# Round boundaries and the last round of the two-phase pipeline: clearing of the class sums, first class mask, distance and alpha steps, and the carried convolution are rescheduled

A Trainium2 kernel in raw Bass, reviewed for correctness before it was run.

## The reference

~~~python
import numpy as np
import jax
import jax.numpy as jnp
def _softmax(x, axis=-1):
    return jax.nn.softmax(x, axis=axis)
def _gelu(x):
    return jax.nn.gelu(x, approximate=True)
def _silu(x):
    return jax.nn.silu(x)
def _sigmoid(x):
    return jax.nn.sigmoid(x)
def _layernorm(x, axis=-1, eps=1e-5):
    m = jnp.mean(x, axis=axis, keepdims=True)
    v = jnp.var(x, axis=axis, keepdims=True)
    return (x - m) / jnp.sqrt(v + eps)
def _scatter_add(tgt, idx, src, axis=0):
    return tgt.at[idx].add(src)
def _segment_sum(src, seg, n):
    return jax.ops.segment_sum(src, seg, n)
kernel_name = 'mk_conv_seq_d1_conv_nchw256_db4037'
def setup_inputs(seed: int = 0):
    np.random.seed(seed)
    _w = jnp.asarray
    def _rec_inputs():
        import jax
        import jax.numpy as jnp
        _gk = jax.random.key(seed)
        x = -7.109e-05 + 0.9999 * jax.random.normal(jax.random.fold_in(_gk, 1), (16, 256, 128, 128), jnp.float32)
        return x
    x = _rec_inputs()
    def _L0_conv_setup():
        import jax, jax.numpy as jnp
        import numpy as np
        EPS = 1e-12
        NUM_CLASSES = 80
        def _l2_normalize(x, axis):
            n = jnp.sqrt(jnp.sum(x * x, axis=axis, keepdims=True))
            return x / jnp.maximum(n, EPS)
        key = jax.random.key(seed)
        k1, k2, k3, k4 = jax.random.split(key, 4)
        B, C, H, W = (16, 256, 128, 128)
        N = NUM_CLASSES
        features = jax.random.normal(k1, (B, C, H, W), dtype=jnp.float32)
        centroids = jax.random.normal(k2, (N, C), dtype=jnp.float32)
        fc_w = jax.random.normal(k3, (C, C, 1, 1), dtype=jnp.float32) * 0.02
        fc_b = jax.random.normal(k4, (C,), dtype=jnp.float32) * 0.01
        return {'features': features, 'centroids': centroids, 'fc_w': fc_w, 'fc_b': fc_b}
    _L0_conv_all = _L0_conv_setup()
    _L0_conv_in = {k: v for k, v in _L0_conv_all.items() if k in ('centroids', 'fc_w', 'fc_b', )}
    del _L0_conv_all
    return {
        "x": x,
        "L0_conv_centroids": _L0_conv_in["centroids"],
        "L0_conv_fc_w": _L0_conv_in["fc_w"],
        "L0_conv_fc_b": _L0_conv_in["fc_b"],
    }
def reference(x, L0_conv_centroids, L0_conv_fc_w, L0_conv_fc_b):
    import jax
    import jax.numpy as jnp
    def _L0_conv_ref(features, centroids, fc_w, fc_b):
        import jax, jax.numpy as jnp
        import numpy as np
        EPS = 1e-12
        NUM_CLASSES = 80
        def _l2_normalize(x, axis):
            n = jnp.sqrt(jnp.sum(x * x, axis=axis, keepdims=True))
            return x / jnp.maximum(n, EPS)
        N = centroids.shape[0]
        sim = jnp.einsum('bchw,nc->bnhw', _l2_normalize(features, axis=1), _l2_normalize(centroids, axis=1))
        idx = jnp.argmax(sim, axis=1)
        mask = jax.nn.one_hot(idx, N, axis=1, dtype=features.dtype)
        sum_x = jnp.einsum('bnhw,bchw->bnc', mask, features)
        count = jnp.sum(mask, axis=(2, 3))[:, :, None]
        cent = sum_x / jnp.maximum(count, 1.0)
        delta = jnp.einsum('bnhw,bnc->bchw', mask, cent) - features
        alpha = jnp.exp(-jnp.mean(jnp.square(delta), axis=1, keepdims=True))
        x = features + alpha * delta
        out = jnp.einsum('bchw,oc->bohw', x, fc_w[:, :, 0, 0]) + fc_b[None, :, None, None]
        return jax.nn.relu(out)
    def _gn(v, G=32, eps=1e-5):
        B_, C_, H_, W_ = v.shape
        g = v.reshape(B_, G, C_ // G, H_, W_)
        m = jnp.mean(g, axis=(2, 3, 4), keepdims=True)
        s = jnp.var(g, axis=(2, 3, 4), keepdims=True)
        return ((g - m) / jnp.sqrt(s + eps)).reshape(v.shape)
    def _ln_c(v, eps=1e-6):
        m = jnp.mean(v, axis=1, keepdims=True)
        s = jnp.var(v, axis=1, keepdims=True)
        return (v - m) / jnp.sqrt(s + eps)
    def _ln_t(v, eps=1e-5):
        m = jnp.mean(v, axis=-1, keepdims=True)
        s = jnp.var(v, axis=-1, keepdims=True)
        return (v - m) / jnp.sqrt(s + eps)
    def _to_tokens(v):
        B_, C_, H_, W_ = v.shape
        return v.reshape(B_, C_, H_ * W_).transpose(0, 2, 1)
    def _from_tokens(t, like):
        B_, C_, H_, W_ = like.shape
        return t.transpose(0, 2, 1).reshape(B_, C_, H_, W_)
    x = _L0_conv_ref(x, L0_conv_centroids, L0_conv_fc_w, L0_conv_fc_b)
    return x
_drawn_inputs = setup_inputs
def setup_inputs(seed=0):
    import zlib
    import numpy as np
    out = dict(_drawn_inputs(seed))
    spreads = {}
    factors = {}
    for name, (base, spread) in spreads.items():
        noise = np.random.default_rng([zlib.crc32(name.encode()), seed]).standard_normal(out[name].shape)
        drawn = base * np.exp(spread * noise) if base else spread * noise
        out[name] = jnp.asarray(drawn.astype(out[name].dtype))
    for name, factor in factors.items():
        out[name] = (out[name] * factor).astype(out[name].dtype)
    return out
~~~

## The kernel before

This version passed the check below.

~~~python
from contextlib import ExitStack
import concourse.bass as bass
from concourse import mybir
FP32 = mybir.dt.float32
FP32R = mybir.dt.float32r
BF16 = mybir.dt.bfloat16
I32 = mybir.dt.int32
ALU = mybir.AluOpType
ACT = mybir.ActivationFunctionType
AX_X = mybir.AxisListType.X
EPS = 1e-12
def centre_smoothing_conv_kernel(nc, x, centroids, fc_w, fc_b, out):
    B, C, H, W = x.shape
    N = centroids.shape[0]
    O = fc_w.shape[0]
    P = 128
    KC = C // P
    OC = O // P
    PIX = 512
    T = PIX // P
    BLOCKS = H * W // PIX
    U = 4
    GROUPS = BLOCKS // U
    CX = C + 2
    x_v = x.rearrange("b (k p) h w -> b p k (h w)", p=P)
    out_v = out.rearrange("b (k p) h w -> b p k (h w)", p=P)
    ctx = ExitStack()
    with ctx:
        def sb(name, shape, dt=FP32):
            return ctx.enter_context(nc.sbuf_tensor(name, shape, dt))
        def pb(name, shape, dt=FP32):
            return ctx.enter_context(nc.psum_tensor(name, shape, dt))
        def sem(name):
            return ctx.enter_context(nc.semaphore(name))
        image = sb("image", [P, BLOCKS, KC, PIX])
        stage = sb("stage", [P, U, KC, PIX])
        ranks = sb("ranks", [P, BLOCKS, T])
        x_hi = sb("x_hi", [P, 2, T, CX], FP32R)
        x_lo = sb("x_lo", [P, 2, T, C], FP32R)
        mask = sb("mask", [P, 2, T, N], FP32R)
        mask16 = sb("mask16", [P, T, N], BF16)
        tied = sb("tied", [P, T, N], BF16)
        rank = tied
        order = sb("order", [P, T, N], BF16)
        best = sb("best", [P, T])
        best_rank = sb("best_rank", [P, T])
        mask_t = sb("mask_t", [N, PIX], FP32R)
        delta = sb("delta", [P, KC, PIX])
        square = sb("square", [P, KC, PIX])
        sq_sum = square[:, 0]
        alpha = square[:, 1]
        moved = sb("moved", [P, KC, PIX])
        moved_hi = sb("moved_hi", [P, KC, PIX], FP32R)
        moved_lo = sb("moved_lo", [P, KC, PIX], FP32R)
        result = sb("result", [P, 2, OC, PIX])
        centre = square[0:N, 0, 0:C]
        centre_hi = sb("centre_hi", [N, C], FP32R)
        centre_lo = sb("centre_lo", [N, C], FP32R)
        count = sb("count", [N, 2])
        class_t = sb("class_t", [P, KC, N])
        w_hi = sb("w_hi", [P, KC, O], FP32R)
        w_lo = sb("w_lo", [P, KC, O], FP32R)
        bias = sb("bias", [P, OC])
        zeros = sb("zeros", [P, CX], BF16)
        ones = sb("ones", [P, P])
        ident = sb("ident", [P, P])
        ident16 = sb("ident16", [P, P], BF16)
        norm = sb("norm", [N, 6])
        cent_in = moved[0:N, 1, 0:C]
        cent_sq = square[0:N, 0, 0:C]
        w_in = delta[:, :, 0:C]
        order_i = moved[:, 0, 0:T * N].bitcast(I32)
        sim_ps = pb("sim_ps", [P, T, N])
        xt_ps = [pb(f"xt_ps{n}", [P, T // 2, C]) for n in range(2)]
        sum_ps = pb("sum_ps", [N, CX])
        centre_ps = [pb(f"centre_ps{n}", [P, PIX]) for n in range(KC)]
        dist_ps = centre_ps[0]
        conv_ps = [pb(f"conv_ps{n}", [P, PIX]) for n in range(OC)]
        mt_ps = conv_ps[1][:, 0:PIX // 2].bitcast(BF16)
        s_const = sem("s_const")
        s_in = sem("s_in")
        s_setup_act = sem("s_setup_act")
        s_setup_dve = sem("s_setup_dve")
        s_setup_pe = sem("s_setup_pe")
        s_load = [sem(f"s_load{n}") for n in range(U)]
        s_copy = [sem(f"s_copy{n}") for n in range(U)]
        s_store = [sem(f"s_store{n}") for n in range(2)]
        s_sim = sem("s_sim")
        s_xt = sem("s_xt")
        s_best = sem("s_best")
        s_kept = sem("s_kept")
        s_mask = sem("s_mask")
        s_mask16 = sem("s_mask16")
        s_hi = sem("s_hi")
        s_lo = sem("s_lo")
        s_sum = sem("s_sum")
        s_cchain = sem("s_cchain")
        s_centre = sem("s_centre")
        s_mt = sem("s_mt")
        s_mtc = sem("s_mtc")
        s_cpix = sem("s_cpix")
        s_delta = sem("s_delta")
        s_square = sem("s_square")
        s_sqsum = sem("s_sqsum")
        s_dist = sem("s_dist")
        s_alpha = sem("s_alpha")
        s_scaled = sem("s_scaled")
        s_scaled1 = sem("s_scaled1")
        s_moved = sem("s_moved")
        s_moved_hi = sem("s_moved_hi")
        s_moved_lo = sem("s_moved_lo")
        s_conv = sem("s_conv")
        s_result = sem("s_result")
        block = ctx.enter_context(nc.Block())
        def rounds(eng, group, finish, begin=lambda b1: None):
            def rest_of_round(b1, b2):
                with eng.Fori(1, GROUPS) as j:
                    group(b1, b2, j, False, False)
                finish(b1, b2)
            begin(0)
            group(0, None, 0, True, False)
            rest_of_round(0, None)
            begin(1)
            group(1, 0, 0, True, False)
            rest_of_round(1, 0)
            with eng.Fori(2, B) as b:
                begin(b)
                group(b, b - 1, 0, True, True)
                rest_of_round(b, b - 1)
            group(None, B - 1, 0, True, True)
            rest_of_round(None, B - 1)
        def start(eng, *counters):
            for counter in counters:
                eng.sem_inc(counter, 1)
        def done(n):
            return n + 1
        def landed(n):
            return (n + 1) * 16
        def nth(b, j, u):
            return b * BLOCKS + j * U + u
        def place(j, u):
            return bass.ds(j * U + u, 1)
        @block.sync
        def _(sp):
            for counter in (*s_load, *s_copy, *s_store):
                sp.sem_inc(counter, 16)
            sp.dma_start(cent_in, centroids).then_inc(s_in, 16)
            sp.dma_start(w_in, fc_w.rearrange("(k p) c h w -> p k (c h w)", p=P)).then_inc(s_in, 16)
            sp.dma_start(bias[:, :], fc_b.rearrange("(k p) -> p k", p=P),
                         allow_slow_non_contiguous=True).then_inc(s_in, 16)
            with sp.Fori(0, B) as b:
                with sp.Fori(0, GROUPS) as j:
                    for u in range(U):
                        sp.wait_ge(s_copy[u], landed(b * GROUPS + j))
                        sp.dma_start(stage[:, u], x_v[b, :, :, bass.ds((j * U + u) * PIX, PIX)]
                                     ).then_inc(s_load[u], 16)
        @block.gpsimd
        def _(pool):
            start(pool, s_scaled1, s_moved_lo)
            nc.gpsimd.memset(ident[:, :], 0.0).then_inc(s_const, 1)
            pool.wait_ge(s_const, 1)
            nc.gpsimd.affine_select(out=ident[:, :], in_=ident[:, :], compare_op=ALU.not_equal, fill=1.0, base=0,
                                    pattern=[[-1, P]], channel_multiplier=1).then_inc(s_const, 1)
            nc.gpsimd.iota(order_i, pattern=[[0, T], [-1, N]], base=N,
                           channel_multiplier=0).then_inc(s_const, 1)
            pool.wait_ge(s_const, 3)
            nc.gpsimd.tensor_copy(ident16[:, :], ident[:, :]).then_inc(s_const, 1)
            nc.gpsimd.tensor_copy(order[:, :, :].rearrange("p t n -> p (t n)"), order_i).then_inc(s_const, 1)
            nc.gpsimd.memset(ones[:, :], 1.0).then_inc(s_const, 1)
            nc.gpsimd.memset(zeros[:, :], 0.0).then_inc(s_const, 1)
            nc.gpsimd.memset(x_hi[:, :, :, C:CX].bitcast(FP32), 1.0).then_inc(s_const, 1)
            def move(n):
                pool.wait_ge(s_alpha, done(n + 1))
                nc.gpsimd.tensor_tensor(delta[:, 1], delta[:, 1], alpha, ALU.mult).then_inc(s_scaled1, 1)
                for k in range(KC):
                    pool.wait_ge(s_moved_hi, done(n * KC + k + 1))
                    nc.gpsimd.tensor_tensor(moved_lo[:, k], moved[:, k], moved_hi[:, k].bitcast(FP32),
                                            ALU.subtract).then_inc(s_moved_lo, 1)
            def group(b1, b2, j, first, carried):
                for u in range(U):
                    if b2 is not None and not (first and u == 0):
                        move(nth(b2, j, u) - 1)
            def finish(b1, b2):
                if b2 is not None:
                    move(nth(b2, GROUPS, -1))
            rounds(pool, group, finish)
        @block.scalar
        def _(act):
            start(act, s_hi, s_mtc, s_square, s_alpha, s_moved_hi, s_result)
            act.wait_ge(s_in, 48)
            nc.scalar.activation(cent_sq, cent_in, ACT.Square, accum_out=norm[:, 0:1]).then_inc(s_setup_act, 1)
            act.wait_ge(s_setup_act, 1)
            nc.scalar.activation(norm[:, 1:2], norm[:, 0:1], ACT.Sqrt).then_inc(s_setup_act, 1)
            nc.scalar.activation(norm[:, 4:5], norm[:, 0:1], ACT.Exp, scale=-1.0)
            for k in range(KC):
                act.wait_ge(s_setup_pe, k + 1)
                nc.scalar.activation(w_hi[:, k, :], conv_ps[k][:, 0:O], ACT.Copy).then_inc(s_setup_act, 1)
            def weigh(n):
                act.wait_ge(s_dist, done(n + 1))
                nc.scalar.activation(alpha, dist_ps[:, :], ACT.Exp, scale=-1.0 / C).then_inc(s_alpha, 1)
            def upper(n):
                for k in range(KC):
                    act.wait_ge(s_moved, done(n * KC + k + 1))
                    nc.scalar.activation(moved_hi[:, k], moved[:, k], ACT.Copy).then_inc(s_moved_hi, 1)
            def upper_x(g, u, n):
                act.wait_ge(s_xt, done(2 * g + n + 1))
                nc.scalar.activation(x_hi[:, u % 2, 2 * n:2 * n + 2, 0:C], xt_ps[n][:, :, :], ACT.Copy).then_inc(s_hi, 1)
            def convolved(b2, j, u):
                n = nth(b2, j, u)
                slot = u % 2
                act.wait_ge(s_store[slot], landed(b2 * (BLOCKS // 2) + j * (U // 2) + u // 2))
                for m, o in enumerate(reversed(range(OC))):
                    act.wait_ge(s_conv, done(n * OC + m + 1))
                    nc.scalar.activation(result[:, slot, o], conv_ps[o][:, :], ACT.Relu,
                                         bias=bias[:, o:o + 1]).then_inc(s_result, 1)
                act.wait_ge(s_result, done((n + 1) * OC))
                act.dma_start(out_v[b2, :, :, bass.ds((j * U + u) * PIX, PIX)], result[:, slot]
                              ).then_inc(s_store[slot], 16)
            def keep(j, u):
                act.dma_start(image[:, place(j, u)].rearrange("p a k n -> p (a k n)"),
                              stage[:, u % U].rearrange("p k n -> p (k n)")).then_inc(s_copy[u % U], 16)
            def group(b1, b2, j, first, carried):
                for u in range(U):
                    behind = not (first and u == 0)
                    if b1 is not None:
                        g = nth(b1, j, u)
                    if b2 is None:
                        upper_x(g, u, 0)
                        upper_x(g, u, 1)
                        keep(j, u)
                        continue
                    h = nth(b2, j, u)
                    if behind:
                        weigh(h - 1)
                    act.wait_ge(s_mt, done(h + 1))
                    nc.scalar.activation(mask_t[:, :], mt_ps[0:N, :], ACT.Copy).then_inc(s_mtc, 1)
                    if behind:
                        upper(h - 1)
                    if b1 is not None:
                        upper_x(g, u, 0)
                        upper_x(g, u, 1)
                        if behind:
                            keep(j, u - 1)
                    if carried and u == 0:
                        convolved(b2 - 1, GROUPS, -1)
                    for k in range(KC):
                        act.wait_ge(s_delta, done(h * KC + k + 1))
                        nc.scalar.activation(square[:, k], delta[:, k], ACT.Square).then_inc(s_square, 1)
                    if behind:
                        convolved(b2, j, u - 1)
            def finish(b1, b2):
                if b2 is not None:
                    weigh(nth(b2, GROUPS, -1))
                    upper(nth(b2, GROUPS, -1))
                    if b1 is not None:
                        keep(GROUPS, -1)
            rounds(act, group, finish)
            convolved(B - 1, GROUPS, -1)
            for slot in range(2):
                act.wait_ge(s_store[slot], landed(B * BLOCKS // 2))
        @block.vector
        def _(dve):
            start(dve, s_sqsum, s_best, s_kept, s_mask, s_mask16, s_lo, s_cchain, s_centre, s_delta, s_scaled, s_moved)
            squared, root, r, s = (norm[:, n:n + 1] for n in range(4))
            steps = [0]
            def then(ins):
                steps[0] += 1
                ins.then_inc(s_setup_dve, 1)
                dve.wait_ge(s_setup_dve, steps[0])
            dve.wait_ge(s_setup_act, 2)
            then(nc.vector.tensor_scalar(root, root, EPS, None, ALU.max))
            then(nc.vector.reciprocal(r, root))
            then(nc.vector.tensor_tensor(s, squared, r, ALU.mult))
            then(nc.vector.tensor_tensor(s, s, root, ALU.add))
            then(nc.vector.tensor_scalar(s, s, 0.5, EPS, ALU.mult, ALU.max))
            then(nc.vector.reciprocal(r, s))
            then(nc.vector.tensor_scalar(cent_sq, cent_in, r, None, ALU.mult))
            dve.wait_ge(s_setup_pe, KC + 1)
            then(nc.vector.tensor_copy(class_t[:, :, :], sim_ps[:, 0:KC, :]))
            for k in range(KC):
                dve.wait_ge(s_setup_act, 3 + k)
                then(nc.vector.tensor_tensor(w_lo[:, k, :], conv_ps[k][:, 0:O], w_hi[:, k, :].bitcast(FP32),
                                             ALU.subtract))
            dve.wait_ge(s_const, 8)
            def per_class(v):
                return v.unsqueeze(2).to_broadcast([P, T, N])
            def move(n, j, u):
                dve.wait_ge(s_alpha, done(n + 1))
                nc.vector.tensor_tensor(delta[:, 0], delta[:, 0], alpha, ALU.mult).then_inc(s_scaled, 1)
                for k, scaled in enumerate((s_scaled, s_scaled1)):
                    dve.wait_ge(scaled, done(n + 1))
                    nc.vector.tensor_tensor(moved[:, k], image[:, place(j, u), k].rearrange("p a n -> p (a n)"),
                                            delta[:, k], ALU.add).then_inc(s_moved, 1)
            def rest_x(g, u, n):
                dve.wait_ge(s_hi, done(2 * g + n + 1))
                nc.vector.tensor_tensor(x_lo[:, u % 2, 2 * n:2 * n + 2, :], xt_ps[n][:, :, :],
                                        x_hi[:, u % 2, 2 * n:2 * n + 2, 0:C].bitcast(FP32),
                                        ALU.subtract).then_inc(s_lo, 1)
            def group(b1, b2, j, first, carried):
                for u in range(U):
                    if b2 is not None:
                        h = nth(b2, j, u)
                        dve.wait_ge(s_kept, done(h + 1))
                        nc.vector.tensor_tensor(mask16[:, :, :], order[:, :, :],
                                                per_class(ranks[:, place(j, u)].rearrange("p a t -> p (a t)")),
                                                ALU.is_equal).then_inc(s_mask16, 1)
                        if not (first and u == 0):
                            move(h - 1, j, u - 1)
                    if b1 is not None:
                        g = nth(b1, j, u)
                        dve.wait_ge(s_sim, done(g + 1))
                        nc.vector.reduce_max(best[:, :], sim_ps[:, :, :], AX_X).then_inc(s_best, 1)
                    if b2 is not None:
                        dve.wait_ge(s_copy[u], landed(b2 * GROUPS + j + 1))
                        dve.wait_ge(s_moved, done(h * KC))
                        for k in range(KC):
                            dve.wait_ge(s_cpix, done(h * KC + k + 1))
                            nc.vector.tensor_tensor(delta[:, k], centre_ps[k][:, :],
                                                    image[:, place(j, u), k].rearrange("p a n -> p (a n)"),
                                                    ALU.subtract).then_inc(s_delta, 1)
                    if b1 is not None:
                        dve.wait_ge(s_best, done(4 * g + 1))
                        nc.vector.tensor_tensor(tied[:, :, :], sim_ps[:, :, :], per_class(best[:, :]),
                                                ALU.is_equal).then_inc(s_best, 1)
                        rest_x(g, u, 0)
                    if b2 is not None:
                        dve.wait_ge(s_square, done((h + 1) * KC))
                        nc.vector.tensor_tensor(sq_sum, square[:, 0], square[:, 1], ALU.add).then_inc(s_sqsum, 1)
                    if b1 is not None:
                        dve.wait_ge(s_best, done(4 * g + 2))
                        nc.vector.tensor_tensor(rank[:, :, :], tied[:, :, :], order[:, :, :],
                                                ALU.mult).then_inc(s_best, 1)
                        rest_x(g, u, 1)
                        dve.wait_ge(s_best, done(4 * g + 3))
                        dve.wait_ge(s_kept, done(g))
                        nc.vector.reduce_max(best_rank[:, :], rank[:, :, :], AX_X).then_inc(s_best, 1)
                        dve.wait_ge(s_best, done(4 * g + 4))
                        nc.vector.tensor_tensor(mask[:, u % 2], order[:, :, :], per_class(best_rank[:, :]),
                                                ALU.is_equal).then_inc(s_mask, 1)
                        if b2 is not None:
                            dve.wait_ge(s_mask16, done(h + 1))
                        nc.vector.tensor_scalar(ranks[:, place(j, u)].rearrange("p a t -> p (a t)"),
                                                best_rank[:, :], 1.0, None, ALU.mult).then_inc(s_kept, 1)
            def finish(b1, b2):
                if b2 is not None:
                    move(nth(b2, GROUPS, -1), GROUPS, -1)
                if b1 is None:
                    return
                dve.wait_ge(s_sum, done((b1 + 1) * BLOCKS))
                nc.vector.tensor_scalar(count[:, 0:1], sum_ps[:, C:C + 1], 1.0, None, ALU.max).then_inc(s_cchain, 1)
                dve.wait_ge(s_cchain, done(b1 * 4 + 1))
                nc.vector.reciprocal(count[:, 1:2], count[:, 0:1]).then_inc(s_cchain, 1)
                dve.wait_ge(s_cchain, done(b1 * 4 + 2))
                nc.vector.tensor_scalar(centre, sum_ps[:, 0:C], count[:, 1:2], None,
                                        ALU.mult).then_inc(s_cchain, 1)
                dve.wait_ge(s_cchain, done(b1 * 4 + 3))
                nc.vector.tensor_copy(centre_hi[:, :], centre).then_inc(s_cchain, 1)
                dve.wait_ge(s_cchain, done(b1 * 4 + 4))
                nc.vector.tensor_tensor(centre_lo[:, :], centre, centre_hi[:, :].bitcast(FP32),
                                        ALU.subtract).then_inc(s_centre, 1)
            rounds(dve, group, finish)
        @block.tensor
        def _(pe):
            start(pe, s_sim, s_xt, s_sum, s_mt, s_cpix, s_dist, s_conv)
            pe.wait_ge(s_in, 48)
            pe.wait_ge(s_const, 8)
            for k in range(KC):
                for o in range(OC):
                    last = nc.tensor.transpose(conv_ps[k][:, o * P:(o + 1) * P], w_in[:, o, k * P:(k + 1) * P],
                                               ident[:, :])
                last.then_inc(s_setup_pe, 1)
            pe.wait_ge(s_setup_dve, 7)
            for k in range(KC):
                last = nc.tensor.transpose(sim_ps[:, k, :], cent_sq[:, k * P:(k + 1) * P], ident[0:N, 0:N])
            last.then_inc(s_setup_pe, 1)
            pe.wait_ge(s_setup_act, 4)
            pe.wait_ge(s_setup_dve, 10)
            def convolve(n):
                pe.wait_ge(s_result, done(n * OC))
                for k in range(KC):
                    pe.wait_ge(s_moved_hi, done(n * KC + k + 1))
                    for o in reversed(range(OC)):
                        for w in (w_hi, w_lo):
                            nc.tensor.matmul(conv_ps[o][:, :], w[:, k, o * P:(o + 1) * P], moved_hi[:, k],
                                             start=(k == 0 and w is w_hi), stop=False)
                for k in range(KC):
                    pe.wait_ge(s_moved_lo, done(n * KC + k + 1))
                    for o in reversed(range(OC)):
                        last = nc.tensor.matmul(conv_ps[o][:, :], w_hi[:, k, o * P:(o + 1) * P], moved_lo[:, k],
                                                start=False, stop=(k == KC - 1))
                        if k == KC - 1:
                            last.then_inc(s_conv, 1)
            def distance(n):
                pe.wait_ge(s_sqsum, done(n + 1))
                nc.tensor.matmul(dist_ps[:, :], ones[:, :], sq_sum, start=True, stop=True).then_inc(s_dist, 1)
            def pick_centres(h, b2, wait_centre):
                if wait_centre:
                    pe.wait_ge(s_centre, done(b2 + 1))
                pe.wait_ge(s_mtc, done(h + 1))
                pe.wait_ge(s_alpha, done(h))
                for k in range(KC):
                    nc.tensor.matmul(centre_ps[k][:, :], centre_hi[:, k * P:(k + 1) * P], mask_t[:, :],
                                     start=True, stop=False)
                    nc.tensor.matmul(centre_ps[k][:, :], centre_lo[:, k * P:(k + 1) * P], mask_t[:, :],
                                     start=False, stop=True).then_inc(s_cpix, 1)
            def add_to_sums(n, u):
                pe.wait_ge(s_mask, done(n + 1))
                pe.wait_ge(s_lo, done(2 * (n + 1)))
                for t in range(T):
                    nc.tensor.matmul(sum_ps[:, :], mask[:, u % 2, t, :], x_hi[:, u % 2, t, :], start=False,
                                     stop=False, skip_group_check=True)
                    last = nc.tensor.matmul(sum_ps[:, 0:C], mask[:, u % 2, t, :], x_lo[:, u % 2, t, :],
                                            start=False, stop=False, skip_group_check=True)
                last.then_inc(s_sum, 1)
            def group(b1, b2, j, first, carried):
                for u in range(U):
                    behind = not (first and u == 0)
                    convolve_behind = behind or carried
                    def products(tiles):
                        for t in tiles:
                            for k in range(KC):
                                last = nc.tensor.matmul(sim_ps[:, t, :], stage[:, u, k, t * P:(t + 1) * P],
                                                        class_t[:, k, :], start=(k == 0), stop=(k == KC - 1))
                        return last
                    if b1 is not None:
                        g = nth(b1, j, u)
                        pe.wait_ge(s_load[u], landed(b1 * GROUPS + j + 1))
                        if behind:
                            pe.wait_ge(s_best, done(4 * g - 2))
                        else:
                            pe.wait_ge(s_mask, done(g))
                        products(range(T // 2))
                    if b2 is not None and behind:
                        distance(nth(b2, j, u) - 1)
                    if b1 is not None:
                        products(range(T // 2, T)).then_inc(s_sim, 1)
                    if b2 is not None:
                        h = nth(b2, j, u)
                        pe.wait_ge(s_result, done((h - 1 if convolve_behind else h) * OC))
                        pe.wait_ge(s_mask16, done(h + 1))
                        for t in range(T):
                            last = nc.tensor.transpose(mt_ps[0:N, t * P:(t + 1) * P], mask16[:, t, :],
                                                       ident16[:, :])
                        last.then_inc(s_mt, 1)
                    if b1 is not None:
                        pe.wait_ge(s_lo, done(2 * g))
                        for t in range(T):
                            for k in range(KC):
                                last = nc.tensor.transpose(xt_ps[t // 2][:, t % 2, k * P:(k + 1) * P],
                                                           stage[:, u, k, t * P:(t + 1) * P], ident[:, :])
                            if t % 2:
                                last.then_inc(s_xt, 1)
                    if carried and u == 0:
                        pe.wait_ge(s_mtc, done(h + 1))
                        convolve(h - 1)
                    if b2 is not None:
                        pick_centres(h, b2, not behind)
                    if b1 is not None and behind:
                        add_to_sums(g - 1, u - 1)
                    if b2 is not None and behind:
                        convolve(h - 1)
            def finish(b1, b2):
                if b2 is not None:
                    distance(nth(b2, GROUPS, -1))
                if b1 is not None:
                    add_to_sums(nth(b1, GROUPS, -1), -1)
            def begin(b1):
                pe.wait_ge(s_centre, done(b1))
                nc.tensor.matmul(sum_ps[:, :], zeros[:, 0:N], zeros[:, :], start=True, stop=False,
                                 skip_group_check=True)
            rounds(pe, group, finish, begin)
            convolve(B * BLOCKS - 1)
_INS = ["x", "L0_conv_centroids", "L0_conv_fc_w", "L0_conv_fc_b"]
def kernel(**inputs):
    import numpy as _np
    import concourse.bacc as _bacc
    from concourse import mybir as _mybir
    from concourse.bass_utils import run_bass_kernel_spmd as _run
    nc = _bacc.Bacc("TRN2", target_bir_lowering=False, num_devices=1)
    arrays, args = {}, []
    for name in _INS:
        a = _np.ascontiguousarray(inputs[name])
        arrays[f"in_{name}_dram"] = a
        args.append(nc.dram_tensor(f"in_{name}_dram", a.shape, _mybir.dt.from_np(a.dtype), kind="ExternalInput").ap())
    shape = inputs["x"].shape
    out_shape = (shape[0], inputs["L0_conv_fc_w"].shape[0], shape[2], shape[3])
    args.append(nc.dram_tensor("out_0_dram", out_shape, _mybir.dt.float32, kind="ExternalOutput").ap())
    centre_smoothing_conv_kernel(nc, *args)
    r = _run(nc, [arrays], core_ids=[0])
    return r.results[0]["out_0_dram"]
~~~

## The change

The change shortens stalls where one image's round meets the next. The sums bank is cleared just before the first accumulation instead of at the top of the round. The first class mask of the next round is built in the previous round's `finish`, and the carried convolution moves behind `pick_centres`. In the last round, which has no first-phase work, `distance(h)` and `weigh(h)` run within block `h`'s own step, so alpha is ready before the next block begins.

~~~diff
--- before.py
+++ after.py
@@ -111,21 +111,18 @@
         s_moved_lo = sem("s_moved_lo")
         s_conv = sem("s_conv")
         s_result = sem("s_result")
         block = ctx.enter_context(nc.Block())
-        def rounds(eng, group, finish, begin=lambda b1: None):
+        def rounds(eng, group, finish):
             def rest_of_round(b1, b2):
                 with eng.Fori(1, GROUPS) as j:
                     group(b1, b2, j, False, False)
                 finish(b1, b2)
-            begin(0)
             group(0, None, 0, True, False)
             rest_of_round(0, None)
-            begin(1)
             group(1, 0, 0, True, False)
             rest_of_round(1, 0)
             with eng.Fori(2, B) as b:
-                begin(b)
                 group(b, b - 1, 0, True, True)
                 rest_of_round(b, b - 1)
             group(None, B - 1, 0, True, True)
             rest_of_round(None, B - 1)
@@ -221,17 +218,18 @@
                               stage[:, u % U].rearrange("p k n -> p (k n)")).then_inc(s_copy[u % U], 16)
             def group(b1, b2, j, first, carried):
                 for u in range(U):
                     behind = not (first and u == 0)
+                    alone = b1 is None
                     if b1 is not None:
                         g = nth(b1, j, u)
                     if b2 is None:
                         upper_x(g, u, 0)
                         upper_x(g, u, 1)
                         keep(j, u)
                         continue
                     h = nth(b2, j, u)
-                    if behind:
+                    if behind and not alone:
                         weigh(h - 1)
                     act.wait_ge(s_mt, done(h + 1))
                     nc.scalar.activation(mask_t[:, :], mt_ps[0:N, :], ACT.Copy).then_inc(s_mtc, 1)
                     if behind:
@@ -240,18 +238,21 @@
                         upper_x(g, u, 0)
                         upper_x(g, u, 1)
                         if behind:
                             keep(j, u - 1)
-                    if carried and u == 0:
-                        convolved(b2 - 1, GROUPS, -1)
                     for k in range(KC):
                         act.wait_ge(s_delta, done(h * KC + k + 1))
                         nc.scalar.activation(square[:, k], delta[:, k], ACT.Square).then_inc(s_square, 1)
+                    if alone:
+                        weigh(h)
                     if behind:
                         convolved(b2, j, u - 1)
+                    elif carried:
+                        convolved(b2 - 1, GROUPS, -1)
             def finish(b1, b2):
                 if b2 is not None:
-                    weigh(nth(b2, GROUPS, -1))
+                    if b1 is not None:
+                        weigh(nth(b2, GROUPS, -1))
                     upper(nth(b2, GROUPS, -1))
                     if b1 is not None:
                         keep(GROUPS, -1)
             rounds(act, group, finish)
@@ -295,16 +296,19 @@
                 dve.wait_ge(s_hi, done(2 * g + n + 1))
                 nc.vector.tensor_tensor(x_lo[:, u % 2, 2 * n:2 * n + 2, :], xt_ps[n][:, :, :],
                                         x_hi[:, u % 2, 2 * n:2 * n + 2, 0:C].bitcast(FP32),
                                         ALU.subtract).then_inc(s_lo, 1)
+            def class_mask(n, at):
+                dve.wait_ge(s_kept, done(n + 1))
+                nc.vector.tensor_tensor(mask16[:, :, :], order[:, :, :],
+                                        per_class(ranks[:, at].rearrange("p a t -> p (a t)")),
+                                        ALU.is_equal).then_inc(s_mask16, 1)
             def group(b1, b2, j, first, carried):
                 for u in range(U):
                     if b2 is not None:
                         h = nth(b2, j, u)
-                        dve.wait_ge(s_kept, done(h + 1))
-                        nc.vector.tensor_tensor(mask16[:, :, :], order[:, :, :],
-                                                per_class(ranks[:, place(j, u)].rearrange("p a t -> p (a t)")),
-                                                ALU.is_equal).then_inc(s_mask16, 1)
+                        if not (first and u == 0):
+                            class_mask(h, place(j, u))
                         if not (first and u == 0):
                             move(h - 1, j, u - 1)
                     if b1 is not None:
                         g = nth(b1, j, u)
@@ -341,8 +345,10 @@
                             dve.wait_ge(s_mask16, done(h + 1))
                         nc.vector.tensor_scalar(ranks[:, place(j, u)].rearrange("p a t -> p (a t)"),
                                                 best_rank[:, :], 1.0, None, ALU.mult).then_inc(s_kept, 1)
             def finish(b1, b2):
+                if b1 is not None:
+                    class_mask(nth(b1, 0, 0), place(0, 0))
                 if b2 is not None:
                     move(nth(b2, GROUPS, -1), GROUPS, -1)
                 if b1 is None:
                     return
@@ -402,8 +408,12 @@
                     nc.tensor.matmul(centre_ps[k][:, :], centre_hi[:, k * P:(k + 1) * P], mask_t[:, :],
                                      start=True, stop=False)
                     nc.tensor.matmul(centre_ps[k][:, :], centre_lo[:, k * P:(k + 1) * P], mask_t[:, :],
                                      start=False, stop=True).then_inc(s_cpix, 1)
+            def clear_sums(b1):
+                pe.wait_ge(s_centre, done(b1))
+                nc.tensor.matmul(sum_ps[:, :], zeros[:, 0:N], zeros[:, :], start=True, stop=False,
+                                 skip_group_check=True)
             def add_to_sums(n, u):
                 pe.wait_ge(s_mask, done(n + 1))
                 pe.wait_ge(s_lo, done(2 * (n + 1)))
                 for t in range(T):
@@ -415,8 +425,9 @@
             def group(b1, b2, j, first, carried):
                 for u in range(U):
                     behind = not (first and u == 0)
                     convolve_behind = behind or carried
+                    alone = b1 is None
                     def products(tiles):
                         for t in tiles:
                             for k in range(KC):
                                 last = nc.tensor.matmul(sim_ps[:, t, :], stage[:, u, k, t * P:(t + 1) * P],
@@ -429,9 +440,9 @@
                             pe.wait_ge(s_best, done(4 * g - 2))
                         else:
                             pe.wait_ge(s_mask, done(g))
                         products(range(T // 2))
-                    if b2 is not None and behind:
+                    if b2 is not None and behind and not alone:
                         distance(nth(b2, j, u) - 1)
                     if b1 is not None:
                         products(range(T // 2, T)).then_inc(s_sim, 1)
                     if b2 is not None:
@@ -449,27 +460,24 @@
                                 last = nc.tensor.transpose(xt_ps[t // 2][:, t % 2, k * P:(k + 1) * P],
                                                            stage[:, u, k, t * P:(t + 1) * P], ident[:, :])
                             if t % 2:
                                 last.then_inc(s_xt, 1)
-                    if carried and u == 0:
-                        pe.wait_ge(s_mtc, done(h + 1))
-                        convolve(h - 1)
                     if b2 is not None:
                         pick_centres(h, b2, not behind)
+                        if alone:
+                            distance(h)
                     if b1 is not None and behind:
+                        if first and u == 1:
+                            clear_sums(b1)
                         add_to_sums(g - 1, u - 1)
-                    if b2 is not None and behind:
+                    if b2 is not None and convolve_behind:
                         convolve(h - 1)
             def finish(b1, b2):
-                if b2 is not None:
+                if b1 is not None and b2 is not None:
                     distance(nth(b2, GROUPS, -1))
                 if b1 is not None:
                     add_to_sums(nth(b1, GROUPS, -1), -1)
-            def begin(b1):
-                pe.wait_ge(s_centre, done(b1))
-                nc.tensor.matmul(sum_ps[:, :], zeros[:, 0:N], zeros[:, :], start=True, stop=False,
-                                 skip_group_check=True)
-            rounds(pe, group, finish, begin)
+            rounds(pe, group, finish)
             convolve(B * BLOCKS - 1)
 _INS = ["x", "L0_conv_centroids", "L0_conv_fc_w", "L0_conv_fc_b"]
 def kernel(**inputs):
     import numpy as _np
~~~

## The check

The check is the build for the chip, then a run in the instruction-level simulator with its race detector on. The run must end, and the outputs must be finite and agree with the reference within bounds. The ways it can end:

A. it passes
B. a data race: two accesses to the same memory (SBUF, PSUM or DRAM) that nothing orders, a PSUM bank conflict among them
C. a semaphore race: a wait that different increments can meet, or an increment or clear that is not ordered with a wait and can change what the wait sees
D. deadlock or hang: instructions wait on each other for ever, whether the build finds the cycle, the simulator stops, or the run times out
E. NaN or inf turns up in an output or on the way
F. wrong values: finite, but they differ from the reference by more than the check allows
G. a read of memory that was never written or still holds another tile's data, or an access out of bounds
H. the build refuses the kernel: no space, an operand or instruction that the hardware rules do not allow, or a check of the builder such as low-precision accumulation
I. the chip stops the program with an error

## The review, before the run

Here `BLOCKS` = 32, `GROUPS` = 8, `B` = 16, and the last round covers blocks 480 to 511.

**Clearing `sum_ps`.** `clear_sums(b1)` runs once per round (`first and u == 1`), directly before the first `add_to_sums`. It waits `s_centre` at `done(b1)`, so the vector reads of the previous sums are over. The work now ahead of that wait has its own guards. The products wait `s_mask` at `done(g)`, the mask transposes wait `s_result` and `s_mask16`, the x transposes wait `s_lo`, and `pick_centres` waits `s_centre`. Safe.

**First class mask in `finish`.** There is still one `s_mask16` increment per block, in block order. Overwriting `mask16` is safe because the vector engine has already waited `s_cpix` of the preceding block, which lies behind that block's transposes. The read of `ranks[0]` waits `s_kept`. The next overwrite of that entry waits `s_mask16` at `done(h + 1)`. Safe.

**Carried convolution.** `convolve(h - 1)` now follows `pick_centres`, which waits `s_mtc`, so the scalar engine has finished with `mt_ps` in `conv_ps[1]`. The scalar engine runs its squares first and then `convolved(b2 - 1, GROUPS, -1)`, which matches. At u=1 the tensor engine waits `s_result` at `done(h * OC)` with the old `h`, and that convolved step supplies it. No cycle.

**Counts in the last round.** Block 479's distance and alpha come from `finish(15, 14)`. Blocks 480 to 511 each get one of each inside `group`, and `finish(None, 15)` adds none. `s_dist` and `s_alpha` each end at 512 plus the start value. The chain delta, square, `s_sqsum`, distance, weigh, next move has no cycle.

**`centre_ps[0]`, `square`, `delta` in the last round.** `distance(h)` follows `s_sqsum`, hence both delta reads. `pick_centres(h + 1)` waits `s_alpha`. The next squares wait `s_delta`, which follows `s_moved` and therefore both readers of alpha. Safe.

**`moved_hi`, `moved_lo`.** `upper(h)` still follows `convolved(h - 1)`, which waited `s_conv`. Pool's write of `moved_lo` follows `s_moved_hi`. Safe.

**`moved`, the least trusted place.** Pool reads `moved[:, 0]` of block h-1 in `nc.gpsimd.tensor_tensor(moved_lo[:, k], moved[:, k], ...)`. The vector engine later overwrites `moved[:, 0]` for block h. For k=0 its `move` waits only `s_alpha` at `done(n + 1)` and its own `s_scaled`; `s_scaled1` is waited afterwards, for k=1. Only the tensor engine ever waits on `s_moved_lo`.

Previously `s_alpha` carried this order indirectly. `moved_lo(h-1)` led to `convolve(h-1)`, then `s_conv`, then the scalar engine's `convolved(h-1)`. `weigh(h)` came after that, at the top of the next step. That still holds while `b1` exists, carried block included.

In the last round the scalar order is `upper(h-1)`, squares(h), `weigh(h)`, and only then `convolved(h-1)`. On the tensor engine `distance(h)` likewise precedes `convolve(h - 1)`. So `s_alpha` for h proves only `convolve(h-2)`, hence `moved_lo(h-2)`.

Take h=480. `weigh(480)` precedes `convolved(14, GROUPS, -1)`, block 479. The vector engine's `move(480)` passes `s_alpha` at 482 and writes `moved[:, 0]`. Its newest knowledge of Pool is `s_scaled1` for block 479, which Pool issues before it reads `moved` for 479. `s_cpix`, `s_square` and `s_copy` bring nothing newer.

The scalar reader is covered by scalar program order, and k=1 by `s_scaled1` of block h behind Pool's program order. Pool's k=0 read against this write has no edge. In time the write probably lands microseconds after the read, so values would likely be right. A detector that follows ordering rather than timing should still report it.

**Shapes, numerics, build.** No new operand forms, dtypes or tensors. The arithmetic is unchanged.

Chances: A 14%, B 78%, C 2%, D 3%, E 0.5%, F 1%, G 0.5%, H 0.5%, I 0.5%.

Forecast: B.

## The result

The version failed with a data race.

~~~text
RaceCondition: Single-core race (core 0)
WRITE(moved) without proper synchronization with prior op READ(moved) which is Pool instruction #1452, but this WRITE is only synchronized with Pool instructions through #1451.
Prior Instruction I-376 :  PL TensorTensor wait:S[s_moved_hi]>=R[Pool_tmp_373] out=[dt.float32r@moved_lo_set:[[1024, 128], [1, 512]]] in=[dt.float32@moved_set:[[1024, 128], [1, 512]], dt.float32@moved_hi_set:[[1024, 128], [1, 512]]] op=AluOpType.subtract  update:S[s_moved_lo]++1
Current Instruction I-3135 : DVE TensorTensor wait:S[s_scaled]>=482 out=[dt.float32@moved_set:[[1024, 128], [1, 512]]] in=[dt.float32@image_set:[[32768, 128], [1, 512]], dt.float32@delta_set:[[1024, 128], [1, 512]]] op=AluOpType.add  update:S[s_moved]++1
~~~

## The repair

A later version passed the same check. Against the failing version:

~~~diff
--- before.py
+++ after.py
@@ -290,6 +290,7 @@
                 nc.vector.tensor_tensor(delta[:, 0], delta[:, 0], alpha, ALU.mult).then_inc(s_scaled, 1)
                 for k, scaled in enumerate((s_scaled, s_scaled1)):
                     dve.wait_ge(scaled, done(n + 1))
+                    dve.wait_ge(s_moved_lo, done(n * KC))
                     nc.vector.tensor_tensor(moved[:, k], image[:, place(j, u), k].rearrange("p a n -> p (a n)"),
                                             delta[:, k], ALU.add).then_inc(s_moved, 1)
             def rest_x(g, u, n):
~~~

## Why

**The message, decoded.** The current instruction waits `S[s_scaled]>=482`. In the vector engine's `move`, the wait is `done(n + 1)`, which is n + 2, so n is 480. That is the k=0 add into `moved[:, 0]`, traced in the last round's first group at u=1, where h is 481 and `move(h - 1, j, u - 1)` runs.

The prior instruction is Pool's `nc.gpsimd.tensor_tensor(moved_lo[:, k], moved[:, k], ...)`, which reads `moved`. The printed patterns name 512 elements per partition and the full 128 partitions.

The vector engine is synchronized through Pool #1451, and the read is #1452, the very next one. That fits the code. The newest Pool event the vector engine has waited for is `s_scaled1` at `done(480)`, in the k=1 part of `move(479)`. Pool posts it from the multiply by alpha, and the next Pool instruction is the k=0 subtraction of block 479. For that block Pool is in `finish`, inside the loop over b, which agrees with the register-held `s_moved_hi` wait in the message. The absolute numbers 1451 and 1452 are not counted out here.

**How the order was lost.** No line ever made the vector engine wait on `s_moved_lo`. In the version before, the order came through `s_alpha`:

- Pool's `moved_lo` of block h-1 was awaited by `convolve(h - 1)`.
- That raised `s_conv`, which the scalar engine awaited in `convolved` of h-1.
- `weigh(h)` came later on the scalar engine, at the top of the next step or, for a round's last block, in `finish`, and raised `s_alpha`.
- The vector engine waited for that `s_alpha` before writing `moved` for block h.

The change reverses both engines in the last round. The tensor engine runs `distance(h)` right after `pick_centres`, ahead of `convolve(h - 1)`. The scalar engine runs `weigh(h)` after the squares, ahead of `convolved`. For h=480 the move of the carried `convolved(b2 - 1, GROUPS, -1)` behind the squares and `weigh` matters as well.

So `s_alpha` at 482 proves convolution only through block 478. The vector engine's own `s_scaled` says nothing of Pool. Its `s_scaled1` wait for block 480 is traced after the k=0 write. By the same trace every block of the last round has the gap; the run stopped at the first.

The k=1 half is ordered: its `s_scaled1` wait is on a Pool instruction that follows both subtractions of the previous block.

**The repair.** The one added line is `dve.wait_ge(s_moved_lo, done(n * KC))`. For n=480 it asks for 961, which is the initial increment by `start` plus two for each of blocks 0 to 479. So both Pool reads of block 479 have completed before the write. For n=0 it asks for 1, which the initial increment meets. It adds no cycle, because what Pool waits for up to its subtractions of block n-1 (`s_alpha` and `s_moved_hi` of block n-1 and of earlier blocks) does not depend on `move(n)`.

This cures the fault: it orders the reader before the writer directly. It is needed at k=0; at k=1 it repeats a wait already met. In rounds with first-phase work the old chain already implies it. The repair leaves the rest of the rescheduling as it was, and that version passed, so the moved clearing of the sums, the early class mask and the carried convolution needed no correction of their own to pass this check.

**Not settled.** The run does not show whether the values would have been wrong, since the detector stopped it. Leaving either `distance` or `weigh` in its old place might also have kept the order; not run.

## On a chip

The hazard is real on a chip, because by the code no wait holds the vector write behind Pool's read, and the Trainium skill's big-picture page calls unsynchronised access to the same memory by two engines a real hazard. If Pool ran late, `moved_lo` of one block would be formed from the next block's `moved` and that block's output would be wrong. The code puts squares, a sum, a distance matmul and an `Exp` in front of the write, so Pool would probably be first; no chip run is shown.

## The review in hindsight

The review forecast B and named the pair that the tool reported: Pool's k=0 read of `moved` for block 479 against the vector write of `move(480)`.

The deciding step was to ask, for each buffer, which wait orders its reader before its next writer, and then to find that the answer was indirect: "Only the tensor engine ever waits on `s_moved_lo`." It then followed that indirect chain through the new order of the last round and got "`s_alpha` for h proves only `convolve(h-2)`". Its number 482 was given for `s_alpha`; the message shows the same value on `s_scaled`, since both waits in `move(480)` are `done(481)`. Its statement that the newest Pool knowledge is `s_scaled1` for block 479 fits the message, in which the read is the very next Pool instruction.

It also kept apart what the detector would say and what the values would probably be, which led to B and not F. Its closed items, among them the `s_alpha` counts, the sums bank, `mask16` and the carried convolution, agree with the repair, which touched none of them.

## What to carry to other kernels

When a change makes a step run earlier, list every buffer whose reuse was ordered only through that step's semaphore. A wait on a counter proves no more than the incrementing instruction and what its engine had done or waited for before it, directly or through other engines, and moving that increment ahead of another wait can silently shorten the proof. For each reader on another engine, find the wait by the next writer that covers it. Where the only path runs through two or more engines, consider a direct wait on the counter that the reading instruction itself raises, as the repair here adds, and check its count for each block and that it closes no cycle.
